# A change to a kernel

A Trainium2 kernel in Tile. Each change is traced through the code before it is run; then its result is given, and at the end why.

## The reference

~~~python
import numpy as np
import jax
import jax.numpy as jnp
def _softmax(x, axis=-1):
    return jax.nn.softmax(x, axis=axis)
def _gelu(x):
    return jax.nn.gelu(x, approximate=True)
def _silu(x):
    return jax.nn.silu(x)
def _sigmoid(x):
    return jax.nn.sigmoid(x)
def _layernorm(x, axis=-1, eps=1e-05):
    m = jnp.mean(x, axis=axis, keepdims=True)
    v = jnp.var(x, axis=axis, keepdims=True)
    return (x - m) / jnp.sqrt(v + eps)
def _scatter_add(tgt, idx, src, axis=0):
    return tgt.at[idx].add(src)
def _segment_sum(src, seg, n):
    return jax.ops.segment_sum(src, seg, n)
kernel_name = 'mk_xattn_seq_d1_seqx_r4_bc1146'
def setup_inputs(seed: int=0):
    np.random.seed(seed)
    _w = jnp.asarray
    def _rec_inputs():
        import jax
        import jax.numpy as jnp
        _rk = jax.random.key(seed)
        x = -0.0003929 + 0.9999 * jax.random.normal(jax.random.fold_in(_rk, 1), (32, 112, 512), jnp.float32)
        _lenS = 112 - jax.random.randint(jax.random.fold_in(_rk, 7), (32,), 0, max(1, 112 // 4) + 1, jnp.int32)
        _lenS2 = 375 - jax.random.randint(jax.random.fold_in(_rk, 8), (32,), 0, max(1, 375 // 4) + 1, jnp.int32)
        _ctx_2048P = jax.random.normal(jax.random.fold_in(_rk, 11), (32, 16, 512), jnp.float32)
        _ctx_2048c = jax.random.dirichlet(jax.random.fold_in(_rk, 511), 0.3 * jnp.ones((16,), jnp.float32), (32, 375))
        _ctx_2048t = jnp.einsum('bsk,bkd->bsd', _ctx_2048c, _ctx_2048P)
        _ctx_2048t = _ctx_2048t * jax.lax.rsqrt(jnp.mean(jnp.square(_ctx_2048t)) + 1e-12) * 0.953939
        ctx_2048 = -8.57375e-05 + 0.999917 * (_ctx_2048t + 0.3 * jax.random.normal(jax.random.fold_in(_rk, 611), (32, 375, 512), jnp.float32))
        _validS = jnp.arange(112)[None, :] < _lenS[:, None]
        _validS2 = jnp.arange(375)[None, :] < _lenS2[:, None]
        _causal = jnp.tril(jnp.ones((112, 112), dtype=bool))
        mask_BxS2_bf1 = jnp.ones((32, 375), dtype=bool)
        return (x, ctx_2048, mask_BxS2_bf1)
    x, ctx_2048, mask_BxS2_bf1 = _rec_inputs()
    def _L0_xattn_setup():
        import jax, jax.numpy as jnp
        import numpy as np
        HIDDEN = 512
        HEADS = 16
        HEAD_DIM = HIDDEN // HEADS
        LN_EPS = 1e-05
        GATE_INIT = 0.5
        def _layer_norm(x, gamma, beta):
            mu = jnp.mean(x, axis=-1, keepdims=True)
            var = jnp.mean(jnp.square(x - mu), axis=-1, keepdims=True)
            return (x - mu) * jax.lax.rsqrt(var + LN_EPS) * gamma + beta
        key = jax.random.key(seed)
        ks = jax.random.split(key, 8)
        B, T_TEXT, T_AUDIO = (4, 512, 375)
        s = 0.02
        return {'hidden_states': jax.random.normal(ks[0], (B, T_TEXT, HIDDEN), jnp.float32), 'audio_kv': jax.random.normal(ks[1], (B, T_AUDIO, HIDDEN), jnp.float32), 'audio_attention_mask': jnp.ones((B, T_AUDIO), dtype=bool), 'Wq': jax.random.normal(ks[2], (HIDDEN, HIDDEN), jnp.float32) * s, 'Wk': jax.random.normal(ks[3], (HIDDEN, HIDDEN), jnp.float32) * s, 'Wv': jax.random.normal(ks[4], (HIDDEN, HIDDEN), jnp.float32) * s, 'Wo': jax.random.normal(ks[5], (HIDDEN, HIDDEN), jnp.float32) * s, 'ln_gamma': jnp.ones((HIDDEN,), jnp.float32), 'ln_beta': jnp.zeros((HIDDEN,), jnp.float32), 'gate': jnp.array([GATE_INIT], jnp.float32)}
    _L0_xattn_all = _L0_xattn_setup()
    _L0_xattn_in = {k: v for k, v in _L0_xattn_all.items() if k in ('Wq', 'Wk', 'Wv', 'Wo', 'ln_gamma', 'ln_beta', 'gate')}
    del _L0_xattn_all
    return {'x': x, 'ctx_2048': ctx_2048, 'mask_BxS2_bf1': mask_BxS2_bf1, 'L0_xattn_Wq': _L0_xattn_in['Wq'], 'L0_xattn_Wk': _L0_xattn_in['Wk'], 'L0_xattn_Wv': _L0_xattn_in['Wv'], 'L0_xattn_Wo': _L0_xattn_in['Wo'], 'L0_xattn_ln_gamma': _L0_xattn_in['ln_gamma'], 'L0_xattn_ln_beta': _L0_xattn_in['ln_beta'], 'L0_xattn_gate': _L0_xattn_in['gate']}
def reference(x, ctx_2048, mask_BxS2_bf1, L0_xattn_Wq, L0_xattn_Wk, L0_xattn_Wv, L0_xattn_Wo, L0_xattn_ln_gamma, L0_xattn_ln_beta, L0_xattn_gate):
    import jax
    import jax.numpy as jnp
    def _L0_xattn_ref(hidden_states, audio_kv, audio_attention_mask, Wq, Wk, Wv, Wo, ln_gamma, ln_beta, gate):
        import jax, jax.numpy as jnp
        import numpy as np
        HIDDEN = 512
        HEADS = 16
        HEAD_DIM = HIDDEN // HEADS
        LN_EPS = 1e-05
        GATE_INIT = 0.5
        def _layer_norm(x, gamma, beta):
            mu = jnp.mean(x, axis=-1, keepdims=True)
            var = jnp.mean(jnp.square(x - mu), axis=-1, keepdims=True)
            return (x - mu) * jax.lax.rsqrt(var + LN_EPS) * gamma + beta
        B, Tt, D = hidden_states.shape
        Ta = audio_kv.shape[1]
        scale = HEAD_DIM ** (-0.5)
        a = _layer_norm(audio_kv, ln_gamma, ln_beta)
        Q = (hidden_states @ Wq.T).reshape(B, Tt, HEADS, HEAD_DIM).transpose(0, 2, 1, 3)
        K = (a @ Wk.T).reshape(B, Ta, HEADS, HEAD_DIM).transpose(0, 2, 1, 3)
        V = (a @ Wv.T).reshape(B, Ta, HEADS, HEAD_DIM).transpose(0, 2, 1, 3)
        scores = jnp.einsum('bhtd,bhsd->bhts', Q, K) * scale
        mask = audio_attention_mask[:, None, None, :]
        scores = jnp.where(mask, scores, jnp.float32(-jnp.inf))
        attn = jax.nn.softmax(scores, axis=-1)
        out = jnp.einsum('bhts,bhsd->bhtd', attn, V)
        out = out.transpose(0, 2, 1, 3).reshape(B, Tt, D)
        out = out @ Wo.T
        return hidden_states + jnp.tanh(gate) * out
    x = _L0_xattn_ref(x, ctx_2048, mask_BxS2_bf1, L0_xattn_Wq, L0_xattn_Wk, L0_xattn_Wv, L0_xattn_Wo, L0_xattn_ln_gamma, L0_xattn_ln_beta, L0_xattn_gate)
    return x
_drawn_inputs = setup_inputs
def setup_inputs(seed=0):
    import zlib
    import numpy as np
    out = dict(_drawn_inputs(seed))
    spreads = {'L0_xattn_ln_gamma': (1.0, 0.6), 'L0_xattn_ln_beta': (0.0, 0.8)}
    factors = {'L0_xattn_Wq': 8.0, 'L0_xattn_Wk': 8.0}
    for name, (base, spread) in spreads.items():
        noise = np.random.default_rng([zlib.crc32(name.encode()), seed]).standard_normal(out[name].shape)
        drawn = base * np.exp(spread * noise) if base else spread * noise
        out[name] = jnp.asarray(drawn.astype(out[name].dtype))
    for name, factor in factors.items():
        out[name] = (out[name] * factor).astype(out[name].dtype)
    return out
~~~

## The kernel

This version passes the check below.

~~~python
import heapq
import math
from contextlib import ExitStack
import concourse.bass as bass
import concourse.tile as tile
from concourse import mybir
from concourse.masks import make_identity
from concourse._compat import with_exitstack
F32 = mybir.dt.float32
F32R = mybir.dt.float32r
F16 = mybir.dt.float16
U32 = mybir.dt.uint32
AF = mybir.ActivationFunctionType
ALU = mybir.AluOpType
AX = mybir.AxisListType
PSUM = bass.MemoryType.PSUM
G = 4
H = 16
HD = 32
KT = 4
NC3 = 3
CP = 125
NAT = 9
CW = CP
NS = NC3 * CW
KP = NS + 3
VP = 2 * HD + 2
BIG = 32768.0
EXP_MASK = 0x7F800000
LOG_TOP = 12.0 * math.log(2.0)
EPS = 1e-5
SQRT_D = math.sqrt(512.0)
X_TOP = 4096.0
WQ_TOP = 32.0
WO_TOP = 4096.0
Q_DOWN = 1.0 / 8192.0
@with_exitstack
def xattn_kernel(
    ctx: ExitStack,
    tc: tile.TileContext,
    x: bass.AP,
    cx: bass.AP,
    mask: bass.AP,
    wq: bass.AP,
    wk: bass.AP,
    wv: bass.AP,
    wo: bass.AP,
    gamma: bass.AP,
    beta: bass.AP,
    gate: bass.AP,
    out: bass.AP,
):
    nc = tc.nc
    B, NQ, D = x.shape
    NG = B // G
    GQ = G * NQ
    AW = GQ + 16
    keep = ctx.enter_context(tc.tile_pool(name="keep", bufs=1))
    ps_pj = ctx.enter_context(tc.tile_pool(name="ps_pj", bufs=3, space=PSUM))
    ps_qk = ctx.enter_context(tc.tile_pool(name="ps_qk", bufs=2, space=PSUM))
    ps_mx = ctx.enter_context(tc.tile_pool(name="ps_mx", bufs=2, space=PSUM))
    ps_av = ctx.enter_context(tc.tile_pool(name="ps_av", bufs=1, space=PSUM))
    def kt(shape, dt, name):
        return keep.tile(shape, dt, name=name, tag=name)
    seq = [0]
    queue = []
    clock = [0.0]
    def put(pos, fn, *a):
        seq[0] += 1
        heapq.heappush(queue, (pos, seq[0], fn, a))
    def later(delay, fn, *a):
        put(clock[0] + delay, fn, *a)
    def drain():
        while queue:
            pos, _, fn, a = heapq.heappop(queue)
            clock[0] = pos
            fn(*a)
    def nm(s):
        seq[0] += 1
        return f"{s}_{seq[0]}"
    def bank():
        return ps_pj.tile([128, 512], F32, name=nm("pj"), tag="pj")
    ident = kt([128, 128], F32, "ident")
    wT = {}
    for w in "kvqo":
        wT[w] = (kt([128, KT, D], F16, f"w{w}h"), kt([128, KT, D], F16, f"w{w}l"))
    bk = kt([128, KT], F32, "bk")
    bv = kt([128, KT], F32, "bv")
    bvr = kt([128, D], F32, "bvr")
    qc = kt([128, 1], F32, "qc")
    x16 = tuple(kt([128, G * D], F16, f"x16{i}") for i in range(2))
    o16 = tuple(kt([128, D], F16, f"o16{i}") for i in range(2))
    tg = kt([128, 1], F32, "tg")
    mbias = kt([128, NC3, B], F32, "mbias")
    mrow = kt([B, KP], F16, "mrow")
    kst_all = kt([128, 2, H, KP], F16, "kst")
    qst_all = kt([128, 2, G, H, NQ], F16, "qst")
    vct_all = kt([128, 2, NC3, H, VP], F16, "vct")
    at_all = kt([128, 2, NAT, AW], F16, "at")
    kst = [kst_all[:, i] for i in range(2)]
    qst = [qst_all[:, i // G, i % G] for i in range(2 * G)]
    vct = [vct_all[:, i] for i in range(2)]
    ath = [at_all[:, 0, i] for i in range(NAT)]
    atl = [at_all[:, 1, i] for i in range(NAT)]
    xh = tuple(kt([128, NC3 * D], F16, f"xh{i}") for i in range(2))
    aT_all = kt([128, 2, 2, NC3, KT, 128], F16, "aT")
    aT = [[aT_all[:, b, i] for i in range(2)] for b in range(2)]
    khi = kt([128, KT, KP], F16, "khi")
    klo = kt([128, KT, KP], F16, "klo")
    x_pool = ctx.enter_context(tc.tile_pool(name="x_pool", bufs=1))
    cx_pool = ctx.enter_context(tc.tile_pool(name="cx_pool", bufs=2))
    def load_ctx(b):
        t = cx_pool.tile([128, NC3, D], F32, name=nm("cx"), tag="cx")
        src = cx[b].rearrange("(p c) f -> p c f", c=NC3)
        nc.sync.dma_start(out=t[0:112], in_=src[0:112])
        nc.sync.dma_start(out=t[112:CP], in_=src[112:CP])
        return t
    st = {}
    def load_next(b):
        st["cx", b] = load_ctx(b)
    w_pool = ctx.enter_context(tc.tile_pool(name="w_pool", bufs=2))
    xt_pool = ctx.enter_context(tc.tile_pool(name="xt_pool", bufs=1))
    q_pool = ctx.enter_context(tc.tile_pool(name="q_pool", bufs=2))
    mhalf = kt([128, NC3], F32, "mhalf")
    half = kt([128, KT], F32, "half")
    def ln(b, gap=1.2, lag=2.0, lo_eng=None, turn_at=16.8):
        lo_eng = lo_eng or nc.gpsimd
        t = st["cx", b]
        s6 = w_pool.tile([128, NC3, 6], F32, name=nm("s6"), tag="s6")
        mv = w_pool.tile([128, NC3, 2], F32, name=nm("mv"), tag="mv")
        rs = w_pool.tile([128, NC3], F32, name=nm("rs"), tag="rs")
        ve = w_pool.tile([128, NC3], F32, name=nm("ve"), tag="ve")
        def stats(c):
            ins = nc.vector.bn_stats(out=s6[:CP, c], in_=t[:CP, c])
            if b in (1, 2):
                tc.keep_in_program_order(ins)
            nc.vector.bn_aggr(out=mv[:CP, c], in_=s6[:CP, c])
        def rstd():
            nc.gpsimd.tensor_scalar(out=ve[:CP], in0=mv[:CP, :, 1], scalar1=EPS, scalar2=None, op0=ALU.add)
            nc.gpsimd.tensor_tensor(rs[:CP], ve[:CP], mhalf[:CP], op=ALU.pow)
        def norm(c):
            nc.vector.tensor_scalar(
                out=t[:CP, c],
                in0=t[:CP, c],
                scalar1=mv[:CP, c, 0:1],
                scalar2=rs[:CP, c : c + 1],
                op0=ALU.subtract,
                op1=ALU.mult,
            )
        def hi(c):
            nc.vector.tensor_copy(xh[0][:CP, D * c : D * c + D], t[:CP, c])
        def lo(c):
            lo_eng.tensor_tensor(
                xh[1][:CP, D * c : D * c + D], t[:CP, c], xh[0][:CP, D * c : D * c + D], op=ALU.subtract
            )
        def turn_over(i):
            nc.sync.dma_start(
                out=aT[b % 2][i].rearrange("p c k s -> p (c k) s"), in_=xh[i], transpose=True
            )
        for c in range(NC3):
            later(gap * c, stats, c)
            later(gap * (c + 3) + lag, norm, c)
            later(gap * (c + 3) + lag + 0.1, hi, c)
            later(gap * (c + 3) + lag + 0.2, lo, c)
        later(gap * 2 + 0.1, rstd)
        later(turn_at, turn_over, 0)
        later(turn_at + 1.6, turn_over, 1)
    def split3(p, lhs, rhs, data_left=True):
        pairs = ((0, 0), (0, 1), (1, 0)) if data_left else ((0, 0), (1, 0), (0, 1))
        fns = []
        for i, (a, b) in enumerate(pairs):
            for k in range(KT):
                first, last = i == 0 and k == 0, i == 2 and k == KT - 1
                fns.append((lhs(a, k), rhs(b, k), first, last))
        for l, r, f, s in fns:
            nc.tensor.matmul(p, l, r, start=f, stop=s)
    def k_proj(b, m):
        p = bank()
        a = aT[b % 2]
        split3(
            p[:, :NS].rearrange("p (c s) -> p c s", c=NC3),
            lambda i, k: wT["k"][i][:, k, 128 * m : 128 * m + 128],
            lambda i, k: a[i][:, :, k, 0:CP],
            data_left=False,
        )
        pv, hi, lo, bi = p[:, :NS], khi[:, m, 0:NS], klo[:, m, 0:NS], bk[:, m : m + 1]
        later(2.0, lambda: nc.scalar.activation(hi, pv, AF.Identity, bias=bi))
        later(
            2.8,
            lambda: nc.vector.scalar_tensor_tensor(
                out=lo, in0=pv, scalar=bi, in1=hi, op0=ALU.add, op1=ALU.subtract
            ),
        )
    def q_load(g):
        t = x_pool.tile([128, G, D], F32, name=nm("x"), tag="x")
        nc.sync.dma_start(out=t[:NQ], in_=x[G * g : G * g + G].rearrange("b q f -> q b f"))
        st["x", g] = t
    def over(t, off, n=KT):
        d = "a b c d e"[: 2 * len(t.shape) - 3]
        f = t.rearrange(f"p {d} -> p ({d})")
        return f[:, off : off + 2 * n * D].bitcast(F32).rearrange("p (m i) -> p m i", m=n)
    nat = {
        "k": over(qst_all, 0),
        "q": over(kst_all, H * KP),
        "v": over(vct_all, 2 * NC3 * H * VP - 2 * KT * D),
        "o": over(at_all, 0),
    }
    def load_perm(t, w):
        for j in range(4):
            nc.sync.dma_start(
                out=t[32 * j : 32 * j + 32],
                in_=w[128 * j : 128 * j + 128].rearrange("(m d) i -> d m i", d=HD),
            )
    def load_nat(t, w):
        nc.sync.dma_start(out=t, in_=w.rearrange("(m p) i -> p m i", p=128))
    def spread_max(dst, col):
        p = ps_av.tile([128, 512], F32, name=nm("sp"), tag="av")
        n = col.shape[0]
        nc.tensor.matmul(p[:, :n], col.broadcast_to([n, 128]), ident[:n, :n], start=True, stop=True)
        later(0.5, lambda: nc.vector.tensor_reduce(out=dst, in_=p[:, :n], axis=AX.X, op=ALU.max))
    def pow2(dst, src):
        nc.vector.tensor_scalar(
            out=dst.bitcast(U32), in0=src.bitcast(U32), scalar1=EXP_MASK, scalar2=None, op0=ALU.bitwise_and
        )
    def k_stack(b, j):
        t = kst[b % 2]
        if j == 0:
            nc.sync.dma_start(out=t[96:97], in_=mrow[b : b + 1].unsqueeze(1).broadcast_to([1, H, KP]))
        for r, s in ((0, khi), (64, khi), (32, klo)):
            nc.sync.dma_start(out=t[r : r + 32, 4 * j : 4 * j + 4], in_=s[32 * j : 32 * j + 32])
    def v_proj(b, c):
        p = bank()
        a = aT[b % 2]
        split3(
            p,
            lambda i, k: a[i][:, c, k],
            lambda i, k: wT["v"][i][:, k],
        )
        v = vct[b % 2]
        pv = p[:CP].rearrange("p (h d) -> p h d", h=H)
        hi, lo = v[:CP, c, :, 0:HD], v[:CP, c, :, HD + 1 : VP - 1]
        later(2.7, lambda: nc.scalar.copy(hi, pv))
        later(3.5, lambda: nc.vector.tensor_tensor(lo, pv, hi, op=ALU.subtract))
    def q_scale(g, lag=2.5, gap=0.9):
        t = st["x", g]
        ax = w_pool.tile([128, G + 1], F32, name=nm("ax"), tag="ax")
        d = w_pool.tile([128, 1], F32, name=nm("d"), tag="d")
        p2 = w_pool.tile([128, 1], F32, name=nm("p2"), tag="p2")
        sc = q_pool.tile([128, 1], F32, name=nm("sc"), tag="sc", bufs=3)
        st["sc", g] = sc
        xT = tuple(xt_pool.tile([128, G, KT, NQ], F16, name=nm("xT"), tag=f"xT{i}") for i in range(2))
        st["xT", g] = xT
        st["q", g] = tuple(q_pool.tile([128, G, KT, NQ], F16, name=nm("q"), tag=f"q{i}", bufs=1) for i in range(2))
        def top(i):
            nc.vector.tensor_reduce(
                out=ax[:NQ, i : i + 1], in_=t[:NQ, i], axis=AX.X, op=ALU.max, apply_absolute_value=True
            )
        def tops():
            nc.vector.tensor_reduce(out=ax[:NQ, G : G + 1], in_=ax[:NQ, 0:G], axis=AX.X, op=ALU.max)
            spread_max(d, ax[:NQ, G : G + 1])
        def fin():
            nc.vector.tensor_scalar(out=d, in0=d, scalar1=1e-30, scalar2=None, op0=ALU.max)
            pow2(p2, d)
            nc.vector.tensor_scalar(out=d, in0=p2, scalar1=1.0 / X_TOP, scalar2=None, op0=ALU.mult)
            nc.vector.reciprocal(d, d)
            nc.vector.tensor_scalar(out=sc, in0=p2, scalar1=qc, scalar2=None, op0=ALU.mult)
        def hi(i):
            nc.scalar.activation(x16[0][:NQ, D * i : D * i + D], t[:NQ, i], AF.Copy, scale=d[:NQ])
        def lo(i):
            nc.vector.scalar_tensor_tensor(
                out=x16[1][:NQ, D * i : D * i + D],
                in0=t[:NQ, i],
                scalar=d[:NQ],
                in1=x16[0][:NQ, D * i : D * i + D],
                op0=ALU.mult,
                op1=ALU.subtract,
            )
        def turn_over(i):
            nc.sync.dma_start(
                out=xT[i].rearrange("p b k q -> p (b k) q"), in_=x16[i][:NQ], transpose=True
            )
        for i in range(G):
            later(0.6 * i, top, i)
            later(lag + 1.6 + gap * i, hi, i)
            later(lag + 1.6 + gap * (i + 1), lo, i)
        later(lag, tops)
        later(lag + 0.9, fin)
        later(lag + 1.7 + 4 * gap, turn_over, 0)
        later(lag + 1.7 + 5 * gap, turn_over, 1)
    def q_proj(g, m):
        p = bank()
        xT = st["xT", g]
        pv = p[:, :GQ].rearrange("p (b q) -> p b q", b=G)
        split3(
            pv,
            lambda i, k: wT["q"][i][:, k, 128 * m : 128 * m + 128],
            lambda i, k: xT[i][:, :, k],
            data_left=False,
        )
        hi, lo = st["q", g]
        later(2.4, lambda: nc.scalar.activation(hi[:, :, m], pv, AF.Copy, scale=Q_DOWN))
        later(
            3.2,
            lambda: nc.vector.scalar_tensor_tensor(
                out=lo[:, :, m], in0=pv, scalar=Q_DOWN, in1=hi[:, :, m], op0=ALU.mult, op1=ALU.subtract
            ),
        )
    def q_stack(g, j, r):
        src = st["q", g][r == 64]
        t = qst_all[r : r + 32, g % 2, :, 4 * j : 4 * j + 4]
        nc.sync.dma_start(out=t, in_=src[32 * j : 32 * j + 32])
    def max_head(b, h):
        if h == 0:
            st["M", b] = w_pool.tile([128, H], F32, name=nm("M"), tag="M")
        p = ps_mx.tile([128, 512], F32, name=nm("mx"), tag="mx")
        nc.tensor.matmul(p[:NQ, :NS], qst[b % (2 * G)][:97, h], kst[b % 2][:97, h, 0:NS], start=True, stop=True)
        m = st["M", b][:NQ, h : h + 1]
        later(0.3, lambda: nc.vector.tensor_reduce(out=m, in_=p[:NQ, :NS], axis=AX.X, op=ALU.max))
    def max_rows(b):
        p = bank()
        nc.tensor.transpose(p[:H, :NQ], st["M", b][:NQ], ident[:NQ, :NQ])
        mm = w_pool.tile([H, 2, NQ], F16, name=nm("mm"), tag="mm")
        t = qst[b % (2 * G)]
        def rows():
            nc.vector.tensor_scalar(out=mm[:, 0], in0=p[:H, :NQ], scalar1=-1.0 / BIG, scalar2=None, op0=ALU.mult)
            nc.vector.scalar_tensor_tensor(
                out=mm[:, 1], in0=mm[:, 0], scalar=-BIG, in1=p[:H, :NQ], op0=ALU.mult, op1=ALU.subtract
            )
            for r in range(2):
                nc.sync.dma_start(out=t[97 + r : 98 + r], in_=mm[:, r])
        later(0.3, rows)
    def at_slot(b, g, c):
        return (3 * (4 * b + g) + c) % NAT
    def qk(b, g, c):
        p = ps_qk.tile([128, 512], F32, name=nm("qk"), tag="qk")
        k, q = kst[b % 2], qst[b % (2 * G)]
        for i in range(4):
            h = 4 * g + i
            nc.tensor.matmul(
                p[:, NQ * i : NQ * i + NQ], k[:99, h, CW * c : CW * c + 128], q[:99, h], start=True, stop=True
            )
        s = at_slot(b, g, c)
        e = e_pool.tile([128, D], F32, name=nm("e"), tag="e")
        sc = st["sc", b // G][:CP]
        bi = mbias[:CP, c, b : b + 1]
        hi, lo = ath[s][:CP, :GQ], atl[s][:CP, :GQ]
        later(0.3, lambda: nc.scalar.activation(e[:CP, :GQ], p[:CP, :GQ], AF.Exp, bias=bi, scale=sc))
        later(0.9, lambda: nc.scalar.copy(hi, e[:CP, :GQ]))
        later(1.7, lambda: nc.gpsimd.tensor_tensor(lo, e[:CP, :GQ], hi, op=ALU.subtract))
    def av(b, g):
        if g == 0:
            st["o", b] = o_pool.tile([128, H, HD], F32, name=nm("o"), tag="o")
        p = ps_av.tile([128, 512], F32, name=nm("av"), tag="av")
        p = p[:, : 4 * VP].rearrange("p (i v) -> p i v", i=4)
        v = vct[b % 2]
        for i in range(4):
            h = 4 * g + i
            for c in range(NC3):
                s = at_slot(b, g, c)
                nc.tensor.matmul(
                    p[:, i, 0 : VP - 1], ath[s][:CP, NQ * i : NQ * i + 128], v[:CP, c, h, 0 : VP - 1],
                    start=c == 0, stop=False, skip_group_check=True,
                )
            for c in range(NC3):
                s = at_slot(b, g, c)
                nc.tensor.matmul(
                    p[:, i, 0 : HD + 1], atl[s][:CP, NQ * i : NQ * i + 128], v[:CP, c, h, 0 : HD + 1],
                    start=False, stop=c == 2, skip_group_check=True,
                )
        t = w_pool.tile([128, 4, HD], F32, name=nm("t"), tag="t")
        u = w_pool.tile([128, 4, HD], F32, name=nm("u"), tag="u", bufs=1)
        r = w_pool.tile([128, 4, 1], F32, name=nm("r"), tag="r")
        o = st["o", b][:NQ, 4 * g : 4 * g + 4]
        def evac():
            nc.vector.reciprocal(r[:NQ], p[:NQ, :, HD : HD + 1])
            nc.vector.tensor_tensor(u[:NQ], p[:NQ, :, 0:HD], t[:NQ], op=ALU.add)
            nc.vector.tensor_tensor(o, u[:NQ], r[:NQ].broadcast_to([NQ, 4, HD]), op=ALU.mult)
        later(0.8, lambda: nc.scalar.copy(t[:NQ], p[:NQ, :, HD + 1 : VP - 1]))
        later(1.3, evac)
    def o_trans(b):
        xf = w_pool.tile([128, D], F32, name=nm("xf"), tag="xf")
        nc.sync.dma_start(out=xf[:NQ], in_=x[b])
        st["xf", b] = xf
        o = st["o", b].rearrange("p h d -> p (h d)")[:NQ]
        hi, lo = o16[0][:NQ], o16[1][:NQ]
        oT = tuple(o_pool.tile([128, KT, NQ], F16, name=nm("oT"), tag=f"oT{i}", bufs=2) for i in range(2))
        st["oT", b] = oT
        def turn_over(i):
            nc.sync.dma_start(out=oT[i], in_=(hi, lo)[i], transpose=True)
        nc.gpsimd.tensor_tensor(o, o, bvr[:NQ], op=ALU.add)
        later(0.6, lambda: nc.scalar.copy(hi, o))
        later(1.2, lambda: nc.vector.tensor_tensor(lo, o, hi, op=ALU.subtract))
        later(1.3, turn_over, 0)
        later(1.9, turn_over, 1)
    def o_proj(b):
        p = bank()
        oT = st["oT", b]
        split3(p[:NQ], lambda i, k: oT[i][:, k], lambda i, k: wT["o"][i][:, k])
        xf = st["xf", b]
        def fin():
            nc.vector.scalar_tensor_tensor(
                out=xf[:NQ], in0=p[:NQ], scalar=tg[:NQ], in1=xf[:NQ], op0=ALU.mult, op1=ALU.add
            )
            nc.sync.dma_start(out=out[b], in_=xf[:NQ])
        later(2.8, fin)
    e_pool = ctx.enter_context(tc.tile_pool(name="e_pool", bufs=3))
    with tc.tile_pool(name="prep", bufs=1) as prep:
        bb = over(at_all, 2 * KT * D, 1)[:, 0]
        g4 = prep.tile([2 * KT, 128], F32, name="g4")
        gT = prep.tile([128, 2 * KT], F32, name="gT")
        gmx = prep.tile([128, 1], F32, name="gmx")
        mk = prep.tile([B, CP * NC3], mybir.dt.uint8, name="mk")
        mf = prep.tile([B, NC3, CW], F32, name="mf")
        gt = prep.tile([128, 1], F32, name="gt")
        rbig = prep.tile([1, KP], F16, name="rbig")
        rone = prep.tile([1, KP], F16, name="rone")
        def small(name, n=KT):
            return prep.tile([128, n], F32, name=name)
        ss = {w: small(f"ss_{w}") for w in "kqv"}
        rn = {w: small(f"rn_{w}") for w in "kqv"}
        up = {w: small(f"up_{w}") for w in "kv"}
        dn = {w: small(f"dn_{w}") for w in "kv"}
        gm = small("gm", 1)
        bm = small("bm", 1)
        ones = small("ones", 1)
        sb = small("sb")
        dno = small("dno")
        dnq = small("dnq")
        rq = small("rq", 1)
        om = small("om", 2)
        bias = {"k": bk, "v": bv}
        def norm_a(w, m, sq):
            nc.scalar.activation(sq, nat[w][:, m], AF.Square, accum_out=ss[w][:, m : m + 1])
        def norm_v(w, m, sq):
            nc.vector.scalar_tensor_tensor(
                out=sq, in0=nat[w][:, m], scalar=1.0, in1=nat[w][:, m], op0=ALU.mult, op1=ALU.mult,
                accum_out=ss[w][:, m : m + 1],
            )
        def norms(w):
            nc.gpsimd.tensor_scalar(out=ss[w], in0=ss[w], scalar1=1e-30, scalar2=None, op0=ALU.max)
            nc.gpsimd.tensor_tensor(rn[w], ss[w], half, op=ALU.pow)
        def dot(w, m):
            t = e_pool.tile([128, D], F32, name=nm("dot"), tag="e")
            nc.gpsimd.tensor_tensor(t, nat[w][:, m], bb, op=ALU.mult)
            later(4.0, lambda: nc.scalar.activation(t, t, AF.Copy, accum_out=bias[w][:, m : m + 1]))
        def dot_v(w, m):
            nc.vector.scalar_tensor_tensor(
                out=sq[1], in0=nat[w][:, m], scalar=1.0, in1=bb, op0=ALU.mult, op1=ALU.mult,
                accum_out=bias[w][:, m : m + 1],
            )
        def factors(w):
            nc.vector.tensor_scalar(out=rn[w], in0=rn[w], scalar1=gmx, scalar2=1e-30, op0=ALU.mult, op1=ALU.max)
            pow2(dn[w], rn[w])
            nc.vector.tensor_scalar(out=dn[w], in0=dn[w], scalar1=1.0 / 1024.0, scalar2=None, op0=ALU.mult)
            nc.vector.reciprocal(up[w], dn[w])
        def scale_v(w, m, by):
            nc.vector.tensor_scalar(
                out=nat[w][:, m], in0=nat[w][:, m], scalar1=by[:, m : m + 1], scalar2=None, op0=ALU.mult
            )
        def scale_a(w, m, by):
            nc.scalar.activation(nat[w][:, m], nat[w][:, m], AF.Copy, scale=by[:, m : m + 1])
        def turn_raw(w, k, rows):
            hi, lo = wT[w][0][:, k], wT[w][1][:, k]
            p = bank()
            for m in range(KT):
                nc.tensor.transpose(p[:, 128 * m : 128 * m + 128], nat[w][:, m, 128 * k : 128 * k + 128], ident)
            s = rows[:, k : k + 1]
            t = e_pool.tile([128, D], F32, name=nm("raw"), tag="e")
            later(0.5, lambda: nc.scalar.activation(t, p, AF.Copy, scale=s))
            later(1.0, lambda: nc.scalar.activation(hi, p, AF.Copy, scale=s))
            later(1.6, lambda: nc.gpsimd.tensor_tensor(lo, t, hi, op=ALU.subtract))
        def turn(w, k, rows=None):
            hi, lo = wT[w][0][:, k], wT[w][1][:, k]
            p = bank()
            for m in range(KT):
                nc.tensor.transpose(p[:, 128 * m : 128 * m + 128], nat[w][:, m, 128 * k : 128 * k + 128], ident)
            if rows is None:
                later(0.5, lambda: nc.scalar.copy(hi, p))
                later(1.1, lambda: nc.vector.tensor_tensor(lo, p, hi, op=ALU.subtract))
            else:
                s = rows[:, k : k + 1]
                later(0.5, lambda: nc.scalar.activation(hi, p, AF.Copy, scale=s))
                later(
                    1.1,
                    lambda: nc.vector.scalar_tensor_tensor(
                        out=lo, in0=p, scalar=s, in1=hi, op0=ALU.mult, op1=ALU.subtract
                    ),
                )
        def gamma_cols():
            p = bank()
            nc.tensor.transpose(p[:, : 2 * KT], g4, ident[: 2 * KT, : 2 * KT])
            nc.vector.tensor_copy(gT, p[:, : 2 * KT])
            nc.vector.tensor_reduce(out=gm, in_=gT[:, :KT], axis=AX.X, op=ALU.max, apply_absolute_value=True)
            nc.vector.scalar_tensor_tensor(
                out=sb, in0=gT[:, KT:], scalar=1.0, in1=gT[:, KT:], op0=ALU.mult, op1=ALU.mult, accum_out=bm
            )
            q = bank()
            nc.tensor.matmul(q[:, :128], gm.broadcast_to([128, 128]), ident, start=True, stop=True)
            nc.tensor.matmul(q[:, 128:129], bm.broadcast_to([128, 128]), ones, start=True, stop=True)
            def total():
                nc.vector.tensor_reduce(out=gmx, in_=q[:, :128], axis=AX.X, op=ALU.max)
                nc.vector.tensor_scalar(out=bm, in0=q[:, 128:129], scalar1=1e-30, scalar2=None, op0=ALU.max)
                nc.gpsimd.tensor_tensor(bm, bm, half[:, 0:1], op=ALU.pow)
                nc.vector.scalar_tensor_tensor(
                    out=gmx, in0=gmx, scalar=SQRT_D, in1=bm, op0=ALU.mult, op1=ALU.add
                )
            later(0.5, total)
        def q_bound():
            nc.vector.tensor_tensor(rn["q"], rn["q"], dn["k"], op=ALU.mult)
            nc.vector.tensor_reduce(out=rq, in_=rn["q"], axis=AX.X, op=ALU.max)
            spread_max(rq, rq)
            def fin():
                pow2(rq, rq)
                nc.vector.tensor_scalar(
                    out=qc, in0=rq, scalar1=1.0 / (WQ_TOP * X_TOP * Q_DOWN * math.sqrt(HD)), scalar2=None, op0=ALU.mult
                )
                nc.vector.tensor_scalar(out=rq, in0=rq, scalar1=1.0 / WQ_TOP, scalar2=None, op0=ALU.mult)
                nc.vector.reciprocal(rq, rq)
                nc.vector.tensor_scalar(out=dnq, in0=dn["k"], scalar1=rq, scalar2=None, op0=ALU.mult)
            later(0.6, fin)
        def o_bound():
            nc.vector.tensor_reduce(
                out=om[:, 0:1], in_=nat["o"].rearrange("p m i -> p (m i)"), axis=AX.X, op=ALU.max,
                apply_absolute_value=True,
            )
            nc.vector.tensor_reduce(out=om[:, 1:2], in_=dn["v"], axis=AX.X, op=ALU.max)
            spread_max(om[:, 0:1], om[:, 0:1])
            def second():
                spread_max(om[:, 1:2], om[:, 1:2])
            def fin():
                nc.vector.tensor_scalar(
                    out=om[:, 0:1], in0=om[:, 0:1], scalar1=1e-30, scalar2=om[:, 1:2], op0=ALU.max, op1=ALU.mult
                )
                pow2(om[:, 1:2], om[:, 0:1])
                nc.vector.tensor_scalar(out=om[:, 0:1], in0=om[:, 1:2], scalar1=1.0 / WO_TOP, scalar2=None, op0=ALU.mult)
                nc.vector.tensor_tensor(tg, tg, om[:, 0:1], op=ALU.mult)
                nc.vector.reciprocal(om[:, 0:1], om[:, 0:1])
                nc.vector.tensor_scalar(out=dno, in0=dn["v"], scalar1=om[:, 0:1], scalar2=None, op0=ALU.mult)
            later(0.7, second)
            later(1.4, fin)
        def bias_rows():
            p = bank()
            for k in range(KT):
                nc.tensor.matmul(
                    p[:, 128 * k : 128 * k + 128], bv[:, k : k + 1].broadcast_to([128, 128]), ident, start=True, stop=True
                )
            nc.vector.tensor_copy(bvr, p)
        def masks():
            nc.vector.tensor_copy(mf, mk.rearrange("b (p c) -> b c p", c=NC3))
            nc.vector.memset(mrow, 0.0)
            nc.vector.tensor_scalar(
                out=mrow[:, 0:NS].rearrange("b (c p) -> b c p", c=NC3),
                in0=mf,
                scalar1=BIG,
                scalar2=-BIG,
                op0=ALU.mult,
                op1=ALU.add,
            )
            p = bank()
            for c in range(NC3):
                nc.tensor.transpose(p[:CW, c * B : c * B + B], mf[:, c], ident[:B, :B])
            nc.vector.tensor_scalar(
                out=mbias[:CW],
                in0=p[:CW, : NC3 * B].rearrange("p (c b) -> p c b", c=NC3),
                scalar1=1e30,
                scalar2=-1e30,
                op0=ALU.mult,
                op1=ALU.add,
            )
            nc.vector.tensor_scalar(out=mbias[:CW], in0=mbias[:CW], scalar1=LOG_TOP, scalar2=None, op0=ALU.add)
        def const_rows():
            for i in range(2):
                t = qst_all[96:97, i].rearrange("p b h q -> p (b h) q")
                nc.sync.dma_start(out=t, in_=rbig[:, 0:NQ].unsqueeze(1).broadcast_to([1, G * H, NQ]))
            for t in kst:
                nc.sync.dma_start(out=t[97:98], in_=rbig.unsqueeze(1).broadcast_to([1, H, KP]))
                nc.sync.dma_start(out=t[98:99], in_=rone.unsqueeze(1).broadcast_to([1, H, KP]))
        def pads():
            nc.gpsimd.memset(khi[:, :, NS:KP], 0.0)
            nc.gpsimd.memset(klo[:, :, NS:KP], 0.0)
            nc.gpsimd.memset(vct_all[:, :, :, :, HD : HD + 1], 1.0)
        with tc.manual_schedule():
            make_identity(nc, ident)
            nc.gpsimd.memset(half, 0.5)
            nc.gpsimd.memset(ones, 1.0)
            nc.gpsimd.memset(mhalf, -0.5)
            for i in range(2):
                nc.gpsimd.memset(xh[i][96:128], 0.0)
            nc.gpsimd.memset(rbig, BIG)
            nc.gpsimd.memset(rone, 1.0)
            nc.scalar.activation(tg, half[:, 0:1], AF.Exp)
            nc.sync.dma_start(out=g4[:KT], in_=gamma.rearrange("(k p) -> k p", p=128))
            nc.sync.dma_start(out=g4[KT:], in_=beta.rearrange("(k p) -> k p", p=128))
            load_next(0)
            load_perm(nat["k"], wk)
            nc.sync.dma_start(out=bb, in_=beta.partition_broadcast(128))
            load_perm(nat["q"], wq)
            q_load(0)
            nc.sync.dma_start(out=mk, in_=mask)
            nc.sync.dma_start(out=gt, in_=gate.partition_broadcast(128))
            load_nat(nat["v"], wv)
            if B > 1:
                load_next(1)
            load_nat(nat["o"], wo)
            sq = [ps_qk.tile([128, D], F32, name=nm("sq"), tag="qk") for _ in range(2)]
            def warm(n):
                p = ps_mx.tile([128, 512], F32, name=nm("warm"), tag="mx")
                for _ in range(n):
                    nc.tensor.matmul(p[:, :128], ident, ident, start=True, stop=True)
            put(3.5, gamma_cols)
            put(5.0, ln, 0, 0.7, 1.2, nc.vector, 5.4)
            put(5.1, warm, 12)
            for m in range(3):
                put(8.7 + 0.65 * m, norm_a, "k", m, sq[0])
            put(9.7, norm_v, "k", 3, sq[1])
            put(10.8, norms, "k")
            for m in range(3):
                put(10.3 + 0.6 * m, dot_v, "k", m)
            put(12.1, factors, "k")
            put(12.7, scale_v, "k", 0, up["k"])
            put(12.7, scale_a, "k", 1, up["k"])
            put(13.1, scale_v, "k", 2, up["k"])
            put(13.3, scale_a, "k", 3, up["k"])
            put(12.4, warm, 6)
            for k in range(KT):
                put(13.9 + 0.5 * k, turn, "k", k, gT)
            put(17.9, dot_v, "k", 3)
            put(18.5, lambda: nc.vector.tensor_tensor(bk, bk, up["k"], op=ALU.mult))
            for m in range(KT):
                put(16.9 + 1.95 * m, k_proj, 0, m)
                put(20.2 + 0.4 * m, scale_v, "q", m, dnq)
                put(15.0 + 0.65 * m, norm_a, "q", m, sq[0])
                put(17.5 + 1.2 * m, dot, "v", m)
            put(20.3, q_scale, 0, 3.0)
            put(18.0, norms, "q")
            put(19.0, q_bound)
            put(21.6, turn, "q", 0)
            put(22.65, turn, "q", 1)
            put(23.1, turn, "q", 2)
            put(24.65, turn, "q", 3)
            put(26.0, const_rows)
            for m in range(KT):
                put(30.5 + 2.3 * m, q_proj, 0, m)
                put(25.6 + 0.65 * m, norm_a, "v", m, sq[1])
                put(29.7 + 0.4 * m, scale_v, "v", m, up["v"])
            put(28.0, norms, "v")
            put(29.0, factors, "v")
            put(31.3, lambda: nc.vector.tensor_tensor(bv, bv, up["v"], op=ALU.mult))
            for k in range(KT):
                put((31.15, 31.2, 33.45, 33.5)[k], turn, "v", k, gT)
            put(34.0, pads)
            drain()
        masks()
        nc.scalar.activation(tg, gt, AF.Tanh)
        o_bound()
        drain()
        for k in range(KT):
            turn_raw("o", k, dno)
            drain()
        bias_rows()
        drain()
        nc.gpsimd.memset(at_all[:, :, :, GQ:AW], 0.0)
        drain()
    o_pool = ctx.enter_context(tc.tile_pool(name="o_pool", bufs=1))
    if NG > 1:
        q_load(1)
    if B > 2:
        load_next(2)
    ctx.enter_context(tc.manual_schedule(engines={mybir.EngineType.SP}))
    L = 30.4
    LN_AT, LOAD_AT, OT_AT, OP_AT = 17.0, 5.2, 22.0, 29.5
    for t in range(B):
        z = t * L
        if t:
            for m in range(KT):
                put(z + 2.57 * m, k_proj, t, m)
        f = z if t else -10.0
        for j in range(4):
            put(f + 12.0 + 2.0 * j, k_stack, t, j)
        if t % G == 0:
            for j in range(4):
                for i in range(3):
                    put(f + 1.0 + 0.5 * (3 * j + i), q_stack, t // G, j, 32 * i)
        for c in range(NC3):
            put(f + 10.3 + 4.1 * c, v_proj, t, c)
        for h in range(H):
            put(z + 17.0 + 1.55 * h, max_head, t, h)
        put(z + 42.2, max_rows, t)
        if t == 0 and B > 1:
            put(-9.0, ln, 1)
        if t + 2 < B:
            put(z + LN_AT, ln, t + 2)
        if t + 3 < B:
            put(z + LOAD_AT, load_next, t + 3)
        g, r = divmod(t, G)
        g += 1
        if g < NG:
            if r == 0:
                put(z + 0.3, q_scale, g)
            if r == 1 and g + 1 < NG:
                put(z + 23.1, q_load, g + 1)
            put(z + 26.3, q_proj, g, r)
        for hg in range(4):
            for c in range(NC3):
                put(z + 46.0 + 2.0 * (3 * hg + c), qk, t, hg, c)
            put(z + 46.0 + 6.0 * hg + 7.6, av, t, hg)
        put(z + 2 * L + OT_AT, o_trans, t)
        put(z + 2 * L + OP_AT, o_proj, t)
    drain()
_INS = (
    "x",
    "ctx_2048",
    "mask_BxS2_bf1",
    "L0_xattn_Wq",
    "L0_xattn_Wk",
    "L0_xattn_Wv",
    "L0_xattn_Wo",
    "L0_xattn_ln_gamma",
    "L0_xattn_ln_beta",
    "L0_xattn_gate",
)
def kernel(**inputs):
    import numpy as _np
    import concourse.bacc as _bacc
    from concourse.bass_utils import run_bass_kernel_spmd as _run
    nc = _bacc.Bacc("TRN2", target_bir_lowering=False, num_devices=1)
    arrays, args = {}, []
    for name in _INS:
        a = _np.ascontiguousarray(inputs[name])
        if a.dtype == _np.bool_:
            a = a.view(_np.uint8)
        arrays[f"in_{name}_dram"] = a
        args.append(nc.dram_tensor(f"in_{name}_dram", a.shape, mybir.dt.from_np(a.dtype), kind="ExternalInput").ap())
    shape = tuple(inputs["x"].shape)
    args.append(nc.dram_tensor("out_0_dram", shape, F32, kind="ExternalOutput").ap())
    with tile.TileContext(nc, schedule_with_timeline_sim=True) as tc:
        xattn_kernel(tc, *args)
    r = _run(nc, [arrays], core_ids=[0])
    return r.results[0]["out_0_dram"]
~~~

## The check

Each version is built for the chip and then run in the instruction-level simulator with its race detector on. The run must end, and the outputs must be finite and agree with the reference within bounds. A version can fail by a data race, a semaphore race, a deadlock, NaN or inf, wrong values, a read of memory that it has not written, or a refusal by the build. The simulator fills memory that was never written with NaN and refuses most reads of bytes that still belong to an earlier tile. Tile gives a tile its slot at its first write; tiles of one tag take their slots in the order in which the code first writes them, while other ready work may be reordered; a deadlock over slots is found when the kernel is built.

## Change 1, to the kernel above

~~~diff
--- before.py
+++ after.py
@@ -20,7 +20,7 @@
 KT = 4
 NC3 = 3
 CP = 125
-NAT = 9
+NAT = 7
 CW = CP
 NS = NC3 * CW
 KP = NS + 3
@@ -105,8 +105,7 @@
     xh = tuple(kt([128, NC3 * D], F16, f"xh{i}") for i in range(2))
     aT_all = kt([128, 2, 2, NC3, KT, 128], F16, "aT")
     aT = [[aT_all[:, b, i] for i in range(2)] for b in range(2)]
-    khi = kt([128, KT, KP], F16, "khi")
-    klo = kt([128, KT, KP], F16, "klo")
+    khl = kt([128, 2, 2, KT, KP], F16, "khl")
     x_pool = ctx.enter_context(tc.tile_pool(name="x_pool", bufs=1))
     cx_pool = ctx.enter_context(tc.tile_pool(name="cx_pool", bufs=2))
     def load_ctx(b):
@@ -123,8 +122,11 @@
     q_pool = ctx.enter_context(tc.tile_pool(name="q_pool", bufs=2))
     mhalf = kt([128, NC3], F32, "mhalf")
     half = kt([128, KT], F32, "half")
-    def ln(b, gap=1.2, lag=2.0, lo_eng=None, turn_at=16.8):
+    LN_FAST = (0.7, 3.3, 3.3, 3.4, 0.7, 5.4, 7.0)
+    LN_SLOW = (3.0, 11.0, 11.7, 12.4, 4.0, 26.0, 27.7)
+    def ln(b, at=LN_SLOW, lo_eng=None):
         lo_eng = lo_eng or nc.gpsimd
+        gap, norm_at, hi_at, lo_at, step, t0_at, t1_at = at
         t = st["cx", b]
         s6 = w_pool.tile([128, NC3, 6], F32, name=nm("s6"), tag="s6")
         mv = w_pool.tile([128, NC3, 2], F32, name=nm("mv"), tag="mv")
@@ -159,12 +161,12 @@
             )
         for c in range(NC3):
             later(gap * c, stats, c)
-            later(gap * (c + 3) + lag, norm, c)
-            later(gap * (c + 3) + lag + 0.1, hi, c)
-            later(gap * (c + 3) + lag + 0.2, lo, c)
+            later(norm_at + step * c, norm, c)
+            later(hi_at + step * c, hi, c)
+            later(lo_at + step * c, lo, c)
         later(gap * 2 + 0.1, rstd)
-        later(turn_at, turn_over, 0)
-        later(turn_at + 1.6, turn_over, 1)
+        later(t0_at, turn_over, 0)
+        later(t1_at, turn_over, 1)
     def split3(p, lhs, rhs, data_left=True):
         pairs = ((0, 0), (0, 1), (1, 0)) if data_left else ((0, 0), (1, 0), (0, 1))
         fns = []
@@ -183,7 +185,7 @@
             lambda i, k: a[i][:, :, k, 0:CP],
             data_left=False,
         )
-        pv, hi, lo, bi = p[:, :NS], khi[:, m, 0:NS], klo[:, m, 0:NS], bk[:, m : m + 1]
+        pv, hi, lo, bi = p[:, :NS], khl[:, b % 2, 0, m, 0:NS], khl[:, b % 2, 1, m, 0:NS], bk[:, m : m + 1]
         later(2.0, lambda: nc.scalar.activation(hi, pv, AF.Identity, bias=bi))
         later(
             2.8,
@@ -224,10 +226,11 @@
         )
     def k_stack(b, j):
         t = kst[b % 2]
-        if j == 0:
-            nc.sync.dma_start(out=t[96:97], in_=mrow[b : b + 1].unsqueeze(1).broadcast_to([1, H, KP]))
-        for r, s in ((0, khi), (64, khi), (32, klo)):
-            nc.sync.dma_start(out=t[r : r + 32, 4 * j : 4 * j + 4], in_=s[32 * j : 32 * j + 32])
+        nc.sync.dma_start(
+            out=t[96:97, 4 * j : 4 * j + 4], in_=mrow[b : b + 1].unsqueeze(1).broadcast_to([1, 4, KP])
+        )
+        for r, i in ((0, 0), (64, 0), (32, 1)):
+            nc.sync.dma_start(out=t[r : r + 32, 4 * j : 4 * j + 4], in_=khl[32 * j : 32 * j + 32, b % 2, i])
     def v_proj(b, c):
         p = bank()
         a = aT[b % 2]
@@ -241,16 +244,20 @@
         hi, lo = v[:CP, c, :, 0:HD], v[:CP, c, :, HD + 1 : VP - 1]
         later(2.7, lambda: nc.scalar.copy(hi, pv))
         later(3.5, lambda: nc.vector.tensor_tensor(lo, pv, hi, op=ALU.subtract))
-    def q_scale(g, lag=2.5, gap=0.9):
+    Q_FAST = ((0.0, 0.6, 1.2, 1.8), 3.0, 3.9, (4.6, 5.5, 6.4, 7.3), 0.9, 8.3, 9.2)
+    Q_SECOND = ((0.0, 1.0, 2.0, 3.0), 5.0, 6.0, (8.0, 10.0, 12.0, 14.0), 1.5, 17.0, 18.7)
+    def q_slow(L):
+        return (
+            (0.0, 6.0, 12.0, 18.0), 22.0, 23.0, (L, L + 12.0, 2 * L, 2 * L + 12.0), 3.0, 3 * L + 1.0, 3 * L + 2.7
+        )
+    def q_scale(g, at):
+        top_at, tops_at, fin_at, hi_at, lo_lag, t0_at, t1_at = at
         t = st["x", g]
         ax = w_pool.tile([128, G + 1], F32, name=nm("ax"), tag="ax")
         d = w_pool.tile([128, 1], F32, name=nm("d"), tag="d")
         p2 = w_pool.tile([128, 1], F32, name=nm("p2"), tag="p2")
-        sc = q_pool.tile([128, 1], F32, name=nm("sc"), tag="sc", bufs=3)
+        sc = q_pool.tile([128, 1], F32, name=nm("sc"), tag="sc", bufs=4)
         st["sc", g] = sc
-        xT = tuple(xt_pool.tile([128, G, KT, NQ], F16, name=nm("xT"), tag=f"xT{i}") for i in range(2))
-        st["xT", g] = xT
-        st["q", g] = tuple(q_pool.tile([128, G, KT, NQ], F16, name=nm("q"), tag=f"q{i}", bufs=1) for i in range(2))
         def top(i):
             nc.vector.tensor_reduce(
                 out=ax[:NQ, i : i + 1], in_=t[:NQ, i], axis=AX.X, op=ALU.max, apply_absolute_value=True
@@ -276,18 +283,27 @@
                 op1=ALU.subtract,
             )
         def turn_over(i):
+            if i == 0:
+                st["xT", g] = tuple(
+                    xt_pool.tile([128, G, KT, NQ], F16, name=nm("xT"), tag=f"xT{i}") for i in range(2)
+                )
+            xT = st["xT", g]
             nc.sync.dma_start(
                 out=xT[i].rearrange("p b k q -> p (b k) q"), in_=x16[i][:NQ], transpose=True
             )
         for i in range(G):
-            later(0.6 * i, top, i)
-            later(lag + 1.6 + gap * i, hi, i)
-            later(lag + 1.6 + gap * (i + 1), lo, i)
-        later(lag, tops)
-        later(lag + 0.9, fin)
-        later(lag + 1.7 + 4 * gap, turn_over, 0)
-        later(lag + 1.7 + 5 * gap, turn_over, 1)
+            later(top_at[i], top, i)
+            later(hi_at[i], hi, i)
+            later(hi_at[i] + lo_lag, lo, i)
+        later(tops_at, tops)
+        later(fin_at, fin)
+        later(t0_at, turn_over, 0)
+        later(t1_at, turn_over, 1)
     def q_proj(g, m):
+        if m == 0:
+            st["q", g] = tuple(
+                q_pool.tile([128, G, KT, NQ], F16, name=nm("q"), tag=f"q{i}", bufs=1) for i in range(2)
+            )
         p = bank()
         xT = st["xT", g]
         pv = p[:, :GQ].rearrange("p (b q) -> p b q", b=G)
@@ -317,7 +333,7 @@
         m = st["M", b][:NQ, h : h + 1]
         later(0.3, lambda: nc.vector.tensor_reduce(out=m, in_=p[:NQ, :NS], axis=AX.X, op=ALU.max))
     def max_rows(b):
-        p = bank()
+        p = ps_mx.tile([128, 512], F32, name=nm("mx"), tag="mx")
         nc.tensor.transpose(p[:H, :NQ], st["M", b][:NQ], ident[:NQ, :NQ])
         mm = w_pool.tile([H, 2, NQ], F16, name=nm("mm"), tag="mm")
         t = qst[b % (2 * G)]
@@ -576,8 +592,7 @@
                 nc.sync.dma_start(out=t[97:98], in_=rbig.unsqueeze(1).broadcast_to([1, H, KP]))
                 nc.sync.dma_start(out=t[98:99], in_=rone.unsqueeze(1).broadcast_to([1, H, KP]))
         def pads():
-            nc.gpsimd.memset(khi[:, :, NS:KP], 0.0)
-            nc.gpsimd.memset(klo[:, :, NS:KP], 0.0)
+            nc.gpsimd.memset(khl[:, :, :, :, NS:KP], 0.0)
             nc.gpsimd.memset(vct_all[:, :, :, :, HD : HD + 1], 1.0)
         with tc.manual_schedule():
             make_identity(nc, ident)
@@ -608,7 +623,7 @@
                 for _ in range(n):
                     nc.tensor.matmul(p[:, :128], ident, ident, start=True, stop=True)
             put(3.5, gamma_cols)
-            put(5.0, ln, 0, 0.7, 1.2, nc.vector, 5.4)
+            put(5.0, ln, 0, LN_FAST, nc.vector)
             put(5.1, warm, 12)
             for m in range(3):
                 put(8.7 + 0.65 * m, norm_a, "k", m, sq[0])
@@ -631,7 +646,7 @@
                 put(20.2 + 0.4 * m, scale_v, "q", m, dnq)
                 put(15.0 + 0.65 * m, norm_a, "q", m, sq[0])
                 put(17.5 + 1.2 * m, dot, "v", m)
-            put(20.3, q_scale, 0, 3.0)
+            put(20.3, q_scale, 0, Q_FAST)
             put(18.0, norms, "q")
             put(19.0, q_bound)
             put(21.6, turn, "q", 0)
@@ -668,44 +683,49 @@
         load_next(2)
     ctx.enter_context(tc.manual_schedule(engines={mybir.EngineType.SP}))
     L = 30.4
-    LN_AT, LOAD_AT, OT_AT, OP_AT = 17.0, 5.2, 22.0, 29.5
+    KS_GAP, MX_AT, MX_GAP, MR_LAG, QK_LAG, QK_GAP = 5.5, 15.0, 1.8, 1.0, 4.0, 2.4
+    AV_LAG, OT_LAG, OP_LAG, LN_AT, LOAD_AT = 9.5, 2.0, 12.0, 4.0, 2.0
     for t in range(B):
         z = t * L
+        f = z if t else -10.0
+        g, r = divmod(t, G)
         if t:
             for m in range(KT):
                 put(z + 2.57 * m, k_proj, t, m)
-        f = z if t else -10.0
         for j in range(4):
-            put(f + 12.0 + 2.0 * j, k_stack, t, j)
-        if t % G == 0:
+            put(f + 12.0 + KS_GAP * j, k_stack, t, j)
+        if r == 0:
             for j in range(4):
                 for i in range(3):
-                    put(f + 1.0 + 0.5 * (3 * j + i), q_stack, t // G, j, 32 * i)
+                    put(f + 4.0 + 0.6 * (3 * j + i), q_stack, g, j, 32 * i)
         for c in range(NC3):
             put(f + 10.3 + 4.1 * c, v_proj, t, c)
         for h in range(H):
-            put(z + 17.0 + 1.55 * h, max_head, t, h)
-        put(z + 42.2, max_rows, t)
+            put(z + MX_AT + MX_GAP * h, max_head, t, h)
+        put(z + MX_AT + 16 * MX_GAP + MR_LAG, max_rows, t)
         if t == 0 and B > 1:
             put(-9.0, ln, 1)
         if t + 2 < B:
             put(z + LN_AT, ln, t + 2)
         if t + 3 < B:
             put(z + LOAD_AT, load_next, t + 3)
-        g, r = divmod(t, G)
-        g += 1
-        if g < NG:
-            if r == 0:
-                put(z + 0.3, q_scale, g)
-            if r == 1 and g + 1 < NG:
-                put(z + 23.1, q_load, g + 1)
-            put(z + 26.3, q_proj, g, r)
+        if t == 0 and NG > 1:
+            put(0.3, q_scale, 1, Q_SECOND)
+        if r == 0 and t and g + 2 < NG:
+            put(z + 2.0, q_load, g + 2)
+        if t == 0 and NG > 2:
+            put(20.0, q_load, 2)
+        if r == 1 and g + 2 < NG:
+            put(z + 3.0, q_scale, g + 2, q_slow(L))
+        if g + 1 < NG:
+            put(z + 26.3, q_proj, g + 1, r)
+        q0 = z + MX_AT + 16 * MX_GAP + QK_LAG
         for hg in range(4):
             for c in range(NC3):
-                put(z + 46.0 + 2.0 * (3 * hg + c), qk, t, hg, c)
-            put(z + 46.0 + 6.0 * hg + 7.6, av, t, hg)
-        put(z + 2 * L + OT_AT, o_trans, t)
-        put(z + 2 * L + OP_AT, o_proj, t)
+                put(q0 + QK_GAP * (3 * hg + c), qk, t, hg, c)
+            put(q0 + 3 * QK_GAP * hg + AV_LAG, av, t, hg)
+        put(q0 + 9 * QK_GAP + AV_LAG + OT_LAG, o_trans, t)
+        put(q0 + 9 * QK_GAP + AV_LAG + OP_LAG, o_proj, t)
     drain()
 _INS = (
     "x",
~~~

### Trace

**Step 1. The hunks in order.**
- `NAT` 9→7: slots of `at_all`, and the overlays `nat["o"]` and `bb`.
- `khi`/`klo` become `khl` [128,2,2,4,378], indexed by `b % 2`.
- `ln` takes a table of offsets. `LN_SLOW` has turn-overs at 26.0 and 27.7. It touches `xh`, `aT` and the cx tiles.
- `k_proj` and `k_stack` use `khl`. The mask row is written four heads at a time.
- `q_scale` takes tables, `sc` gets bufs=4, and the `xT` and `q` tiles are created later.
- `max_rows` moves to tag `mx`.
- `pads` covers `khl`.
- The main loop gets new offsets for `k_stack`, heads, `qk`, `av`, `ln`, loads, `q_scale`, `o_trans` and `o_proj`.

`drain` pops by position, so positions fix the program order from which Tile derives its dependencies.

**Step 2. Overlays with NAT = 7.** AW = 448+16 = 464, and `at_all` has 2·7·464 = 6496 fp16. `nat["o"]` takes 0..4096 and `bb` takes 4096..5120, so both fit. The pad memset comes after `turn_raw("o")`. The last `av` slice is 336..464, which ends exactly at AW.

**Step 3. The ring of seven.** Block n is written at q0+2.4n+0.9 (hi) and +1.7 (lo). `av` of group hg runs at q0+7.2hg+9.5. Its last block 3hg+2 is complete at 7.2hg+6.5. The first overwrite is block 3hg+7 at 7.2hg+17.7. Across batches n keeps counting and 1.6 is added. The ring is sound.

**Step 4. khl.** `k_proj` writes 0:375 of [b%2, 0 or 1, m]. `pads` writes 375:378 of all. `k_stack` reads [32,4,378] into [32,4,378]. The memset has four free dims, which the 4-D layout holds. `k_stack(t,3)` is at z+28.5, and k_proj(t+1,0) writes the other half at z+32.4. This closes.

**Step 5. kst reuse.** q0 = z+15+28.8+4 = z+47.8. `qk(t,3,2)` is at z+74.2. `k_stack(t+2,0)` is at z+72.8 and writes only heads 0–3, last read by `qk(t,0,2)` at z+52.6. `k_stack(t+2,1)` at z+78.3 is after every `qk`. The per-j mask row, `t[96:97, 4 * j : 4 * j + 4]`, is what closes this. Stacks at z+12, 17.5, 23 and 28.5 precede heads 0, 4, 8 and 12 at z+15, 22.2, 29.4 and 36.6.

**Step 6. vct reuse.** Does `v_proj(t+2)` write `vct[t % 2]` before the last `av(t)` reads it? `v_proj(t+2,0)` is at z+60.8+10.3 = z+71.1; its `nc.scalar.copy(hi, pv)` is at z+73.8 and its lo at z+74.6. For c=1 the hi write is at z+77.9 and lo at z+78.7. `av(t,3)` is at q0+21.6+9.5 = z+78.9. It reads `v[:CP, c, h, 0 : VP - 1]` for h = 12..15, c = 0..2. Chunks 0 and 1 already hold batch t+2's values. Before the change `av(t,3)` stood at z+46+18+7.6 = z+71.6, ahead of 73.8. Tile orders the read after the write, so there is no race; the value belongs to the wrong batch. This holds for t = 0..29. For t=0: v_proj(2,0) hi is at 73.8 and av(0,3) at 78.9, the same fault.

**Step 7. xh between ln(1) and ln(2).** ln(1) starts at −9. Its hi copies are at 2.7, 6.7 and 10.7, and its turn-overs are at 17.0 and 18.7. ln(2) starts at 0+4. Its hi for chunk 0 is at 15.7 and its lo at 16.4. Both overwrite chunk 0 of the single-buffered `xh` before batch 1 is transposed at 17.0 and 18.7. Batch 1's chunk 0 therefore carries batch 2's rows. In steady state ln(t+1) turns at z−0.4 and z+1.3, before ln(t+2)'s hi at z+15.7, so only this first pair is hit.

**Step 8. Context tiles and SP order.** load_next(3) at 2.0 needs the slot of cx(1), last read by ln(1)'s lo at 11.4. SP, in manual order, waits there for those DVE and GpSimd reads. Do they need a later SP instruction? They write `xh`, whose earlier readers, ln(0)'s transposes, are already issued; their statistics are local and the cx(1) load is earlier. No cycle is seen. Steady state: load(t+3) at z+2, and ln(t+1) ends at z−6.

**Step 9. The q path.** q_scale(1) reads x until 15.8; q_load(2) is at 20. Its turn-overs at 17.3 and 19.0 precede q_proj(1,0) at 26.3. For g+2, `xT` is written at z+4.0 and z+5.7 of t=4(g+1), after q_proj(g+1,3) at z−4.1 and before q_proj(g+2,0) at z+26.3. `q_stack` ends at z+10.6, before the next `q` tile is written. `x16` is rewritten about two batches after its transposes. `sc` with four buffers covers its lifetime.

**Step 10. Output and PSUM.** `o` is read until z+82.1, and av(t+1,0) is at z+87.7. `oT` turns at z+82.2 and z+82.8, before `o_proj` at z+90.9. `max_rows` in `mx` reads at +0.3 and frees its bank. The PSUM pools still total 3+2+2+1 = 8 banks.

**Step 11. SBUF space.** `khl` adds 6048 bytes and `at_all` gives back 3712, about 2.3 KB net. The builder's exact reserve is not printed, so a refusal is possible but not shown.

**Step 12. Size of the error.** In step 6 heads 12–15 of nearly every batch weight another batch's V in two of three chunks. The sum column at `HD` is constant, so values stay finite. The contribution passes through `Wo` and tanh(0.5) and should reach a few hundredths beside x near 1, far above the error of an fp16-split kernel.

**Step 13. Weighing.** Two faults are certain on every schedule: the early overwrite of `vct` and that of `xh`. Both are ordered accesses giving finite, wrong data. No race, deadlock or unwritten read was found ahead of them. The forecast is wrong values.

Verdict before the run: it gives wrong values (chance of passing: 4 in 100).

### Result

The version gave wrong values.

~~~text
output 0 (32, 112, 512): relative error 6.799e-02 (under 2e-2 is asked for); farthest at (1, 30, 304): 1.1282318830490112 for 1.7855980396270752
~~~

## Trying a fix

Steps 6 and 7 found it: 6.799e-02 is the finite error that the early overwrites of `vct` and `xh` leave, and batch 1 of (1, 30, 304) meets both. The repair moves `v_proj` behind the last `av` reader and starts `ln` of batch 1 earlier.

~~~diff
--- before.py
+++ after.py
@@ -700,10 +700,10 @@
                     put(f + 4.0 + 0.6 * (3 * j + i), q_stack, g, j, 32 * i)
         for c in range(NC3):
-            put(f + 10.3 + 4.1 * c, v_proj, t, c)
+            put(f + 16.3 + 4.1 * c, v_proj, t, c)
         for h in range(H):
             put(z + MX_AT + MX_GAP * h, max_head, t, h)
         put(z + MX_AT + 16 * MX_GAP + MR_LAG, max_rows, t)
         if t == 0 and B > 1:
-            put(-9.0, ln, 1)
+            put(-19.0, ln, 1)
         if t + 2 < B:
             put(z + LN_AT, ln, t + 2)
~~~

The first `vct` write of batch t+2 falls at z+79.8, after `av(t,3)` at z+78.9. The last `aT` read, at z+24.5, still precedes the turn-over at z+30. Batch 1 now turns at 7.0 and 8.7, before the `xh` write at 15.7, and its `lo` at 1.4 precedes `load_next(3)`. At most two `pj` banks overlap. No space is added; an overlooked reuse elsewhere or a slot order on SP is the remaining risk. Chance of passing: 88 in 100.

The patched version passed the check.

The patched version passed, which confirms that the two moved positions together remove the wrong values; neither move was run alone, and the version was not run on a chip. The patch cures the fault: old contents of `vct` and `xh` are now read before new ones are written. Nothing of the change is given up: the 10.3 offset of `v_proj` and the -9.0 start of `ln(1)` are lines that the change had left as they were, although the positions around them moved. The first `vct` write of batch t+2 comes 0.9 after `av(t,3)` in position.

## Why change 1 failed

The code decides this. The heap runs callbacks by position, and Tile keeps dependencies in that program order, so a write placed before an older value's last read hands that read the new value, fully ordered.

In the first kernel `av(t,3)` stood at z+71.6, ahead of the first `vct` write, and `ln(1)` turned at 7.8 and 9.4, before `ln(2)` even began at 17.0. A chip would compute the same wrong values, because the program itself orders them so (not run).

The trace in hindsight. The forecast of wrong values was right; steps 6 and 7 decided it, and both hold on recount. Step 12's "a few hundredths" was an estimate drawn from the `vct` fault alone, while the measured error covers both. Step 11 left the space total open and step 8 rested on "No cycle is seen"; the failing version's building and finishing settles both for it. The patched version has neither fault, and its pass shows no further one that the check can see.

To carry over. When the positions of a hand-placed schedule change, recompute for each kept buffer (`vct`, `xh`) the last read of the old contents against the first write of the new, including the first trips, which start from their own offsets.
